# A change to a kernel

A Trainium2 kernel in Tile for eight cores. Each change is traced through the code before it is run; then its result is given, and at the end why.

## The inputs

From the reference program:

~~~python
kernel_name = 'mk_adj_resnorm_d2_adj_r2_97ec63'
~~~

The reference program's inputs, by name, type and shape, before any split over the cores:

~~~text
x: bfloat16 [4096, 512]
adj: bfloat16 [4096, 4096]
L0_gnn_key: bfloat16 [4096, 512]
L0_gnn_value: bfloat16 [4096, 512]
L0_gnn_Wq: bfloat16 [512, 512]
L0_gnn_bq: bfloat16 [512]
L0_gnn_Wk: bfloat16 [512, 512]
L0_gnn_bk: bfloat16 [512]
L0_gnn_Wv: bfloat16 [512, 512]
L0_gnn_bv: bfloat16 [512]
L0_gnn_Wm: bfloat16 [512, 512]
L0_gnn_bm: bfloat16 [512]
L1_gnn_W: bfloat16 [512, 512]
L1_gnn_b: bfloat16 [512]
~~~

## The kernel

This version passes the check below.

~~~python
import concourse.bass as bass
from concourse import mybir
from concourse.masks import make_identity
BF = mybir.dt.bfloat16
I16 = mybir.dt.int16
F32 = mybir.dt.float32
ACT = mybir.ActivationFunctionType
OP = mybir.AluOpType
GROUPS = [list(range(8))]
KB = 1024
BIG = 1.0e9
SCALE = 1.0 / (64.0 * BIG)
THR = 1.0e-5 / BIG
EPS = 1.0e-5
def input_shard_spec():
    rows = (("core_a", "core_b", "hbm"), None)
    return {"x": rows, "adj": rows}
def kernel(tc, ins, outs):
    nc = tc.nc
    out = outs[0]
    x, adj = ins["x"], ins["adj"]
    key, value = ins["L0_gnn_key"], ins["L0_gnn_value"]
    def kview(w):
        return w[:, :].rearrange("(k p) d -> p k d", p=128)
    arena = tc.tile_pool(name="arena", bufs=1)
    with arena as ar:
        def at(shape, dt, off_kb, name):
            return ar.tile(shape, dt, name=name, offset=int(off_kb * KB))
        keyT = at([128, 4, 4096], BF, 0, "keyT")
        val = at([128, 32, 512], BF, 32, "val")
        adjT = at([128, 32, 512], BF, 64, "adjT")
        Wq = at([128, 4, 512], BF, 96, "Wq")
        Wk = at([128, 4, 512], BF, 100, "Wk")
        Msb = at([128, 4, 512], BF, 104, "Msb")
        Wv = at([128, 4, 512], BF, 108, "Wv")
        qT = at([128, 4, 512], BF, 112, "qT")
        xn = at([128, 4, 512], BF, 116, "xn")
        G = at([128, 4, 512], BF, 120, "G")
        WT = at([128, 4, 512], BF, 124, "WT")
        WmT = at([128, 4, 512], BF, 128, "WmT")
        xT = at([128, 4, 512], BF, 132, "xT")
        warm = at([128, 512], BF, 143, "warm")
        zrow = at([128, 512], F32, 136, "zrow")
        brow = at([128, 512], BF, 138, "brow")
        bmrow = at([128, 512], BF, 139, "bmrow")
        ident = at([128, 128], BF, 140, "ident")
        bias16 = at([16, 128], BF, 140.25, "bias16")
        bcol = at([128, 16], BF, 140.5, "bcol")
        wc = at([128, 4], BF, 140.5625, "wc")
        bqw = at([128, 4], F32, 140.59375, "bqw")
        csb = at([128, 4], F32, 140.625, "csb")
        epsb = at([128, 1], F32, 140.65625, "epsb")
        bqB = at([128, 4, 128], BF, 141, "bqB")
        bvB = at([128, 4, 128], BF, 142, "bvB")
        wk_cm = tc.tile_pool(name="wk", bufs=2)
        pu_cm = tc.psum_pool(name="pu", bufs=1)
        ps_cm = tc.psum_pool(name="ps", bufs=2)
        wk = wk_cm.__enter__()
        pu = pu_cm.__enter__()
        ps = ps_cm.__enter__()
        nc.scalar.preload_act_table_set("natural_log_exp_and_others")
        nc.vector.memset(warm[:], 0.0)
        nc.vector.memset(epsb[:], EPS)
        wq, wkk = ins["L0_gnn_Wq"], ins["L0_gnn_Wk"]
        for k in range(4):
            nc.sync.dma_start(Wq[:, k, :], wq[k * 128:(k + 1) * 128, :])
            nc.scalar.dma_start(Wk[:, k, :], wkk[k * 128:(k + 1) * 128, :])
        for j, b in enumerate(("bq", "bk", "bv")):
            nc.gpsimd.dma_start(
                bias16[4 * j:4 * j + 4, :],
                ins["L0_gnn_" + b][:].rearrange("(k p) -> k p", p=128),
            )
        make_identity(nc, ident[:])
        nc.gpsimd.dma_start(bmrow[:], ins["L0_gnn_bm"][:].partition_broadcast(128))
        nc.gpsimd.dma_start(brow[:], ins["L1_gnn_b"][:].partition_broadcast(128))
        nc.sync.dma_start_transpose(xT[:], x[:, :])
        adjn = {}
        def load_adj(i, c):
            a = wk.tile([128, 1024], BF, name="adjn", bufs=5)
            nc.sync.dma_start(a[:], adj[i * 128:(i + 1) * 128, c * 1024:(c + 1) * 1024])
            adjn[i, c] = a
        def load_val(c):
            nc.sync.dma_start(
                val[:, c * 8:(c + 1) * 8, :],
                value[c * 1024:(c + 1) * 1024, :].rearrange("(k p) d -> p k d", p=128),
            )
        def load_adjT(c):
            nc.sync.dma_start_transpose(adjT[:, c * 4:(c + 1) * 4, :], adj[:, c * 512:(c + 1) * 512])
        for c in range(4):
            for h in range(2):
                lo = c * 1024 + h * 512
                nc.sync.dma_start_transpose(keyT[:, :, lo:lo + 512], key[lo:lo + 512, :])
            load_adj(0, c)
            load_adj(1, c)
        wp = pu.tile([128, 512], F32, name="e", tag="e")
        for _ in range(9):
            nc.tensor.matmul(wp[:], warm[:, 0:128], warm[:], start=True, stop=True)
        ms = [ps.tile([128, 2, 512], F32, name="s", tag="s") for _ in range(2)]
        for k in range(4):
            for i in range(4):
                nc.tensor.matmul(ms[i // 2][:, i % 2, :], Wq[:, k, i * 128:(i + 1) * 128], Wk[:, k, :], start=k == 0, stop=k == 3)
        for i in range(4):
            if i % 2:
                nc.vector.tensor_copy(Msb[:, i, :], ms[i // 2][:, i % 2, :])
            else:
                nc.scalar.copy(Msb[:, i, :], ms[i // 2][:, i % 2, :])
        pb = pu.tile([128, 1024], BF, name="tp", tag="tp")
        nc.tensor.transpose(pb[:, 0:12], bias16[0:12, :], ident[0:12, 0:12])
        nc.vector.tensor_copy(bcol[:, 0:12], pb[:, 0:12])
        for k in range(4):
            nc.gpsimd.tensor_copy(bqB[:, k, :], bcol[:, k:k + 1].to_broadcast([128, 128]))
            nc.gpsimd.tensor_copy(bvB[:, k, :], bcol[:, 8 + k:9 + k].to_broadcast([128, 128]))
        sm = pu.tile([128, 512], F32, name="u", tag="u", bufs=2)
        for i in range(4):
            for k in range(4):
                nc.tensor.matmul(sm[:, 4 + i:5 + i], Wk[:, k, i * 128:(i + 1) * 128], bcol[:, k:k + 1], start=k == 0, stop=k == 3)
        nc.vector.tensor_scalar(bqw[:], sm[:, 4:8], SCALE, None, OP.mult)
        qs = [ps.tile([128, 2, 512], F32, name="s", tag="s") for _ in range(2)]
        for i in range(4):
            q = qs[i // 2][:, i % 2, :]
            for k in range(4):
                nc.tensor.matmul(q, Msb[:, k, i * 128:(i + 1) * 128], xT[:, k, :], start=k == 0, stop=k == 3)
            if i % 2:
                nc.vector.tensor_scalar(qT[:, i, :], q, SCALE, bqw[:, i:i + 1], OP.mult, OP.add)
            else:
                nc.scalar.activation(qT[:, i, :], q, ACT.Identity, bias=bqw[:, i:i + 1], scale=SCALE)
        for i in range(4):
            for k in range(4):
                nc.tensor.matmul(sm[:, i:i + 1], Wq[:, k, i * 128:(i + 1) * 128], bcol[:, 4 + k:5 + k], start=k == 0, stop=k == 3)
        nc.vector.tensor_copy(wc[:], sm[:, 0:4])
        sc = pu.tile([128, 512], F32, name="u", tag="u", bufs=2)
        for i in range(4):
            for k in range(4):
                nc.tensor.matmul(sc[:, i:i + 1], xT[:, k, i * 128:(i + 1) * 128], wc[:, k:k + 1], start=k == 0, stop=False)
            for k in range(4):
                nc.tensor.matmul(sc[:, i:i + 1], bqB[:, k, :], bcol[:, 4 + k:5 + k], start=False, stop=k == 3)
        nc.vector.tensor_scalar(csb[:], sc[:, 0:4], SCALE, None, OP.mult)
        def prep_G():
            for i in range(4):
                g = pu.tile([128, 512], F32, name="e", tag="e")
                for k in range(4):
                    nc.tensor.matmul(g[:], Wv[:, k, i * 128:(i + 1) * 128], WmT[:, k, :], start=k == 0, stop=k == 3)
                nc.scalar.copy(G[:, i, :], g[:])
            z = pu.tile([128, 512], F32, name="e", tag="e")
            for k in range(4):
                nc.tensor.matmul(z[:], bvB[:, k, :], WmT[:, k, :], start=k == 0, stop=k == 3)
            nc.vector.tensor_add(zrow[:], z[:], bmrow[:])
        us, mxs, PTs, pr = {}, {}, {}, {}
        def start_scores(i):
            us[i] = wk.tile([128, 4096], BF, name="u", bufs=3)
            mxs[i] = wk.tile([128, 4], F32, name="mx", bufs=4)
        def scores(i, c):
            s = ps.tile([128, 1024], F32, name="s", tag="s")
            for h in range(2):
                for k in range(4):
                    lo = c * 1024 + h * 512
                    nc.tensor.matmul(
                        s[:, h * 512:(h + 1) * 512], qT[:, k, i * 128:(i + 1) * 128],
                        keyT[:, k, lo:lo + 512], start=k == 0, stop=k == 3)
            t = wk.tile([128, 1024], BF, name="t")
            if c == 0:
                nc.vector.scalar_tensor_tensor(t[:], s[:], csb[:, i:i + 1], adjn[i, c][:], OP.add, OP.mult)
            else:
                sb = wk.tile([128, 1024], BF, name="sb")
                nc.scalar.activation(sb[:], s[:], ACT.Identity, bias=csb[:, i:i + 1])
                nc.gpsimd.tensor_tensor(t[:], sb[:], adjn[i, c][:], OP.mult)
            hm = wk.tile([128, 1024], BF, name="hm")
            nc.vector.tensor_scalar(hm[:].bitcast(I16), t[:].bitcast(I16), 0x7FFF, None, OP.bitwise_and)
            nc.vector.tensor_scalar(hm[:], hm[:], THR, None, OP.is_lt)
            nc.vector.tensor_tensor_reduce(
                us[i][:, c * 1024:(c + 1) * 1024], t[:], hm[:], scale=BIG, scalar=-3.0e38,
                op0=OP.subtract, op1=OP.max, accum_out=mxs[i][:, c:c + 1])
        def softmax(i):
            u = us[i]
            nm = wk.tile([128, 1], F32, name="nm")
            mb = wk.tile([128, 1], BF, name="mb")
            nc.vector.tensor_reduce(mb[:], mxs[i][:], mybir.AxisListType.X, OP.max)
            nc.vector.tensor_scalar(nm[:], mb[:], -1.0, None, OP.mult)
            rs = wk.tile([128, 2], F32, name="rs")
            for c in range(2):
                sl = slice(c * 2048, (c + 1) * 2048)
                nc.scalar.activation(u[:, sl], u[:, sl], ACT.Exp, bias=nm[:], accum_out=rs[:, c:c + 1])
            r1 = wk.tile([128, 1], F32, name="r1")
            nc.vector.tensor_reduce(r1[:], rs[:], mybir.AxisListType.X, OP.add)
            ri = wk.tile([128, 1], F32, name="ri", bufs=4)
            nc.vector.reciprocal(ri[:], r1[:])
            pr[i] = ri
        def transpose_P(i):
            PT = wk.tile([128, 32, 128], BF, name="PT", bufs=2)
            for c in range(2):
                nc.sync.dma_start_transpose(PT[:, c * 16:(c + 1) * 16, :], us[i][:, c * 2048:(c + 1) * 2048])
            PTs[i] = PT
        def attend(i):
            acc = pu.tile([128, 512], F32, name="u", tag="u", bufs=2)
            for m in range(32):
                nc.tensor.matmul(acc[:], PTs[i][:, m, :], val[:, m, :], start=m == 0, stop=m == 31)
            return acc
        def layernorm(h, o):
            st = wk.tile([128, 6], F32, name="st")
            nc.vector.bn_stats(st[:], h)
            ag = wk.tile([128, 2], F32, name="ag")
            nc.vector.bn_aggr(ag[:], st[:])
            rl = wk.tile([128, 1], F32, name="rl")
            nc.scalar.activation(rl[:], ag[:, 1:2], ACT.Ln, bias=epsb[:])
            nc.scalar.activation(rl[:], rl[:], ACT.Exp, scale=-0.5)
            nc.vector.tensor_scalar(o, h, ag[:, 0:1], rl[:], OP.subtract, OP.mult)
        def transpose4(src):
            tp = pu.tile([128, 4, 128], BF, name="tp", tag="tp")
            for k in range(4):
                nc.tensor.transpose(tp[:, k, :], src[:, k * 128:(k + 1) * 128], ident[:])
            o = O4[n4[0] % 2]
            n4[0] += 1
            nc.vector.tensor_copy(o[:], tp[:])
            return o
        def epilogue(i, acc):
            un = UN
            nc.scalar.activation(un[:], acc[:], ACT.Copy, scale=pr[i][:])
            uT = transpose4(un)
            at_ = pu.tile([128, 512], F32, name="e", tag="e")
            for k in range(4):
                nc.tensor.matmul(at_[:], uT[:, k, :], G[:, k, :], start=k == 0, stop=k == 3)
            xz = XZ[i % 2]
            nc.gpsimd.tensor_tensor(xz[:], xn[:, i, :], zrow[:], OP.add)
            h1 = H1
            nc.vector.tensor_add(h1[:], at_[:], xz[:])
            layernorm(h1[:], xn[:, i, :])
            x1T = transpose4(xn[:, i, :])
            yp = pu.tile([128, 512], F32, name="e", tag="e")
            for k in range(4):
                nc.tensor.matmul(yp[:], x1T[:, k, :], WT[:, k, :], start=k == 0, stop=k == 3)
            y = YO[i % 2]
            nc.scalar.copy(y[:], yp[:])
            return y
        start_scores(0)
        start_scores(1)
        for c in range(4):
            scores(0, c)
            scores(1, c)
        softmax(0)
        softmax(1)
        for c in range(4):
            load_adj(2, c)
        nc.sync.dma_start_transpose(WmT[:], ins["L0_gnn_Wm"][:, :])
        nc.sync.dma_start(Wv[:], kview(ins["L0_gnn_Wv"]))
        load_val(0)
        load_val(1)
        start_scores(2)
        for c in range(4):
            scores(2, c)
        prep_G()
        for c in range(4):
            load_adj(3, c)
        softmax(2)
        transpose_P(0)
        load_val(2)
        load_val(3)
        transpose_P(1)
        start_scores(3)
        for c in range(4):
            scores(3, c)
        softmax(3)
        nc.sync.dma_start(xn[:], kview(x))
        nc.sync.dma_start_transpose(WT[:], ins["L1_gnn_W"][:, :])
        XZ = [at([128, 512], F32, 128 + 2 * j, f"XZ{j}") for j in range(2)]
        H1 = at([128, 512], F32, 132, "H1")
        UN = at([128, 512], BF, 134, "UN")
        YO = [at([128, 512], BF, 135, "YO0"), at([128, 512], BF, 142, "YO1")]
        O4 = [at([128, 4, 128], BF, 141, "O4a"), at([128, 4, 128], BF, 143, "O4b")]
        n4 = [0]
        acc = attend(0)
        transpose_P(2)
        for c in range(4):
            load_adjT(c)
        y0 = epilogue(0, acc)
        acc = attend(1)
        transpose_P(3)
        for c in range(4, 8):
            load_adjT(c)
        ps_cm.__exit__(None, None, None)
        pa_cm = tc.psum_pool(name="pa", bufs=1, reuse_waits="tile")
        pa = pa_cm.__enter__()
        Y = [at([128, 8, 512], BF, (96, 104, 0, 8)[i], f"Y{i}") for i in range(4)]
        ys = [y0, None, None, None]
        with tc.collective(replica_groups=GROUPS, shared_outs=[t[:] for t in Y], sems=4) as cc:
            for i in range(4):
                if i == 1:
                    ys[i] = epilogue(i, acc)
                elif i > 1:
                    acc = attend(i)
                    ys[i] = epilogue(i, acc)
                inc = cc.remote_dma_broadcast_einops(Y[i][:], ys[i][:], remote_sem=cc.sems[i], repeat="R p f -> S p R f")
                cc.wait_inc(cc.sems[i], inc, acquire=[Y[i][:]])
        accs = [pa.tile([128, 512], F32, name=f"acc{i}") for i in range(4)]
        def agg(i, j):
            for r in range(8):
                nc.tensor.matmul(accs[i][:], adjT[:, r * 4 + j, i * 128:(i + 1) * 128], Y[j][:, r, :],
                                 start=j == 0 and r == 0, stop=j == 3 and r == 7)
        def finish(i):
            z = XZ[i % 2]
            nc.vector.tensor_add(z[:], accs[i][:], brow[:])
            h = H1
            nc.vector.scalar_tensor_tensor(h[:], z[:], 0.0, xn[:, i, :], OP.max, OP.add)
            o = YO[i % 2]
            layernorm(h[:], o[:])
            return o
        O = [at([128, 8, 512], BF, (16, 24, 32, 40)[i], f"O{i}") for i in range(4)]
        ov = out[:, :].rearrange("(r j p) d -> j p r d", r=8, j=4, p=128)
        for i in (0, 1):
            for j in (0, 1, 2):
                agg(i, j)
        with tc.collective(replica_groups=GROUPS, shared_outs=[t[:] for t in O], sems=4) as cc:
            for i in range(4):
                for j in range(4):
                    if i > 1 or j == 3:
                        agg(i, j)
                o = finish(i)
                inc = cc.remote_dma_broadcast_einops(O[i][:], o[:], remote_sem=cc.sems[i], repeat="R p f -> S p R f")
                cc.wait_inc(cc.sems[i], inc, acquire=[O[i][:]])
                nc.sync.dma_start(ov[i], O[i][:])
        pa_cm.__exit__(None, None, None)
        pu_cm.__exit__(None, None, None)
        wk_cm.__exit__(None, None, None)
~~~

## The check

Each version is built for the chip and then run in the instruction-level simulator with its race detector on. The run must end, and the outputs must be finite and agree with the reference within bounds. A version can fail by a data race, a semaphore race, a deadlock, NaN or inf, wrong values, a read of memory that it has not written, or a refusal by the build. The simulator fills memory that was never written with NaN and refuses most reads of bytes that still belong to an earlier tile. Tile gives a tile its slot at its first write; tiles of one tag take their slots in the order in which the code first writes them, while other ready work may be reordered; a deadlock over slots is found when the kernel is built.

## Change 1, to the kernel above

~~~diff
--- before.py
+++ after.py
@@ -1,5 +1,6 @@
 import concourse.bass as bass
 from concourse import mybir
+from concourse.libnrt import PhysicalAddress, get_dma_mask_from_physical, logical_to_physical_core_id
 from concourse.masks import make_identity
 BF = mybir.dt.bfloat16
 I16 = mybir.dt.int16
@@ -8,6 +9,7 @@
 OP = mybir.AluOpType
 GROUPS = [list(range(8))]
 KB = 1024
+PE, POOL = mybir.EngineType.PE, mybir.EngineType.Pool
 BIG = 1.0e9
 SCALE = 1.0 / (64.0 * BIG)
 THR = 1.0e-5 / BIG
@@ -58,6 +60,8 @@
         wk = wk_cm.__enter__()
         pu = pu_cm.__enter__()
         ps = ps_cm.__enter__()
+        order_cm = tc.manual_schedule(engines={PE})
+        order_cm.__enter__()
         nc.scalar.preload_act_table_set("natural_log_exp_and_others")
         nc.vector.memset(warm[:], 0.0)
         nc.vector.memset(epsb[:], EPS)
@@ -71,8 +75,6 @@
                 ins["L0_gnn_" + b][:].rearrange("(k p) -> k p", p=128),
             )
         make_identity(nc, ident[:])
-        nc.gpsimd.dma_start(bmrow[:], ins["L0_gnn_bm"][:].partition_broadcast(128))
-        nc.gpsimd.dma_start(brow[:], ins["L1_gnn_b"][:].partition_broadcast(128))
         nc.sync.dma_start_transpose(xT[:], x[:, :])
         adjn = {}
         def load_adj(i, c):
@@ -93,10 +95,14 @@
             load_adj(0, c)
             load_adj(1, c)
         wp = pu.tile([128, 512], F32, name="e", tag="e")
-        for _ in range(9):
+        for _ in range(5):
             nc.tensor.matmul(wp[:], warm[:, 0:128], warm[:], start=True, stop=True)
         ms = [ps.tile([128, 2, 512], F32, name="s", tag="s") for _ in range(2)]
+        pb = pu.tile([128, 1024], BF, name="tp", tag="tp")
         for k in range(4):
+            if k == 3:
+                nc.tensor.transpose(pb[:, 0:12], bias16[0:12, :], ident[0:12, 0:12])
+                nc.vector.tensor_copy(bcol[:, 0:12], pb[:, 0:12])
             for i in range(4):
                 nc.tensor.matmul(ms[i // 2][:, i % 2, :], Wq[:, k, i * 128:(i + 1) * 128], Wk[:, k, :], start=k == 0, stop=k == 3)
         for i in range(4):
@@ -104,30 +110,28 @@
                 nc.vector.tensor_copy(Msb[:, i, :], ms[i // 2][:, i % 2, :])
             else:
                 nc.scalar.copy(Msb[:, i, :], ms[i // 2][:, i % 2, :])
-        pb = pu.tile([128, 1024], BF, name="tp", tag="tp")
-        nc.tensor.transpose(pb[:, 0:12], bias16[0:12, :], ident[0:12, 0:12])
-        nc.vector.tensor_copy(bcol[:, 0:12], pb[:, 0:12])
+        sm = pu.tile([128, 512], F32, name="u", tag="u", bufs=2)
+        for i in range(4):
+            for k in range(4):
+                nc.tensor.matmul(sm[:, 4 + i:5 + i], Wk[:, k, i * 128:(i + 1) * 128], bcol[:, k:k + 1], start=k == 0, stop=k == 3)
+        nc.vector.tensor_scalar(bqw[:], sm[:, 4:8], SCALE, None, OP.mult)
+        for i in range(4):
+            for k in range(4):
+                nc.tensor.matmul(sm[:, i:i + 1], Wq[:, k, i * 128:(i + 1) * 128], bcol[:, 4 + k:5 + k], start=k == 0, stop=k == 3)
+        nc.vector.tensor_copy(wc[:], sm[:, 0:4])
         for k in range(4):
             nc.gpsimd.tensor_copy(bqB[:, k, :], bcol[:, k:k + 1].to_broadcast([128, 128]))
             nc.gpsimd.tensor_copy(bvB[:, k, :], bcol[:, 8 + k:9 + k].to_broadcast([128, 128]))
-        sm = pu.tile([128, 512], F32, name="u", tag="u", bufs=2)
-        for i in range(4):
-            for k in range(4):
-                nc.tensor.matmul(sm[:, 4 + i:5 + i], Wk[:, k, i * 128:(i + 1) * 128], bcol[:, k:k + 1], start=k == 0, stop=k == 3)
-        nc.vector.tensor_scalar(bqw[:], sm[:, 4:8], SCALE, None, OP.mult)
         qs = [ps.tile([128, 2, 512], F32, name="s", tag="s") for _ in range(2)]
+        for k in range(4):
+            for i in range(4):
+                nc.tensor.matmul(qs[i // 2][:, i % 2, :], Msb[:, k, i * 128:(i + 1) * 128], xT[:, k, :], start=k == 0, stop=k == 3)
         for i in range(4):
             q = qs[i // 2][:, i % 2, :]
-            for k in range(4):
-                nc.tensor.matmul(q, Msb[:, k, i * 128:(i + 1) * 128], xT[:, k, :], start=k == 0, stop=k == 3)
             if i % 2:
                 nc.vector.tensor_scalar(qT[:, i, :], q, SCALE, bqw[:, i:i + 1], OP.mult, OP.add)
             else:
                 nc.scalar.activation(qT[:, i, :], q, ACT.Identity, bias=bqw[:, i:i + 1], scale=SCALE)
-        for i in range(4):
-            for k in range(4):
-                nc.tensor.matmul(sm[:, i:i + 1], Wq[:, k, i * 128:(i + 1) * 128], bcol[:, 4 + k:5 + k], start=k == 0, stop=k == 3)
-        nc.vector.tensor_copy(wc[:], sm[:, 0:4])
         sc = pu.tile([128, 512], F32, name="u", tag="u", bufs=2)
         for i in range(4):
             for k in range(4):
@@ -136,16 +140,17 @@
                 nc.tensor.matmul(sc[:, i:i + 1], bqB[:, k, :], bcol[:, 4 + k:5 + k], start=False, stop=k == 3)
         nc.vector.tensor_scalar(csb[:], sc[:, 0:4], SCALE, None, OP.mult)
         def prep_G():
-            for i in range(4):
-                g = pu.tile([128, 512], F32, name="e", tag="e")
+            for i in range(5):
+                tag = ("e", "u", "u", "e", "u")[i]
+                g = pu.tile([128, 512], F32, name=tag, tag=tag, bufs=2 if tag == "u" else 1)
                 for k in range(4):
-                    nc.tensor.matmul(g[:], Wv[:, k, i * 128:(i + 1) * 128], WmT[:, k, :], start=k == 0, stop=k == 3)
-                nc.scalar.copy(G[:, i, :], g[:])
-            z = pu.tile([128, 512], F32, name="e", tag="e")
-            for k in range(4):
-                nc.tensor.matmul(z[:], bvB[:, k, :], WmT[:, k, :], start=k == 0, stop=k == 3)
-            nc.vector.tensor_add(zrow[:], z[:], bmrow[:])
-        us, mxs, PTs, pr = {}, {}, {}, {}
+                    lhsT = Wv[:, k, i * 128:(i + 1) * 128] if i < 4 else bvB[:, k, :]
+                    nc.tensor.matmul(g[:], lhsT, WmT[:, k, :], start=k == 0, stop=k == 3)
+                if i < 4:
+                    nc.scalar.copy(G[:, i, :], g[:])
+                else:
+                    nc.vector.tensor_add(zrow[:], g[:], bmrow[:])
+        us, mxs, PTs, pr, nms, rss = {}, {}, {}, {}, {}, {}
         def start_scores(i):
             us[i] = wk.tile([128, 4096], BF, name="u", bufs=3)
             mxs[i] = wk.tile([128, 4], F32, name="mx", bufs=4)
@@ -158,7 +163,7 @@
                         s[:, h * 512:(h + 1) * 512], qT[:, k, i * 128:(i + 1) * 128],
                         keyT[:, k, lo:lo + 512], start=k == 0, stop=k == 3)
             t = wk.tile([128, 1024], BF, name="t")
-            if c == 0:
+            if c == i:
                 nc.vector.scalar_tensor_tensor(t[:], s[:], csb[:, i:i + 1], adjn[i, c][:], OP.add, OP.mult)
             else:
                 sb = wk.tile([128, 1024], BF, name="sb")
@@ -170,40 +175,45 @@
             nc.vector.tensor_tensor_reduce(
                 us[i][:, c * 1024:(c + 1) * 1024], t[:], hm[:], scale=BIG, scalar=-3.0e38,
                 op0=OP.subtract, op1=OP.max, accum_out=mxs[i][:, c:c + 1])
-        def softmax(i):
-            u = us[i]
-            nm = wk.tile([128, 1], F32, name="nm")
+        def row_max(i):
+            nms[i] = wk.tile([128, 1], F32, name="nm")
+            rss[i] = wk.tile([128, 4], F32, name="rs")
             mb = wk.tile([128, 1], BF, name="mb")
             nc.vector.tensor_reduce(mb[:], mxs[i][:], mybir.AxisListType.X, OP.max)
-            nc.vector.tensor_scalar(nm[:], mb[:], -1.0, None, OP.mult)
-            rs = wk.tile([128, 2], F32, name="rs")
+            nc.vector.tensor_scalar(nms[i][:], mb[:], -1.0, None, OP.mult)
+        def exps(i, c):
+            sl = slice(c * 1024, (c + 1) * 1024)
+            nc.scalar.activation(us[i][:, sl], us[i][:, sl], ACT.Exp, bias=nms[i][:], accum_out=rss[i][:, c:c + 1])
+        def row_sum(i):
+            r1 = wk.tile([128, 1], F32, name="r1")
+            nc.vector.tensor_reduce(r1[:], rss[i][:], mybir.AxisListType.X, OP.add)
+            pr[i] = wk.tile([128, 1], F32, name="ri", bufs=4)
+            nc.vector.reciprocal(pr[i][:], r1[:])
+        def transpose_P(i):
+            PTs[i] = wk.tile([128, 32, 128], BF, name="PT", bufs=2)
             for c in range(2):
-                sl = slice(c * 2048, (c + 1) * 2048)
-                nc.scalar.activation(u[:, sl], u[:, sl], ACT.Exp, bias=nm[:], accum_out=rs[:, c:c + 1])
-            r1 = wk.tile([128, 1], F32, name="r1")
-            nc.vector.tensor_reduce(r1[:], rs[:], mybir.AxisListType.X, OP.add)
-            ri = wk.tile([128, 1], F32, name="ri", bufs=4)
-            nc.vector.reciprocal(ri[:], r1[:])
-            pr[i] = ri
-        def transpose_P(i):
-            PT = wk.tile([128, 32, 128], BF, name="PT", bufs=2)
-            for c in range(2):
-                nc.sync.dma_start_transpose(PT[:, c * 16:(c + 1) * 16, :], us[i][:, c * 2048:(c + 1) * 2048])
-            PTs[i] = PT
+                nc.sync.dma_start_transpose(PTs[i][:, c * 16:(c + 1) * 16, :], us[i][:, c * 2048:(c + 1) * 2048])
         def attend(i):
             acc = pu.tile([128, 512], F32, name="u", tag="u", bufs=2)
+            accu[i] = acc
             for m in range(32):
                 nc.tensor.matmul(acc[:], PTs[i][:, m, :], val[:, m, :], start=m == 0, stop=m == 31)
-            return acc
-        def layernorm(h, o):
-            st = wk.tile([128, 6], F32, name="st")
-            nc.vector.bn_stats(st[:], h)
+                yield
+        def take(filler, n):
+            for _ in range(n):
+                if next(filler, 0) == 0:
+                    return
+        def norm_scale(st, o, h):
             ag = wk.tile([128, 2], F32, name="ag")
-            nc.vector.bn_aggr(ag[:], st[:])
+            nc.vector.bn_aggr(ag[:], st)
             rl = wk.tile([128, 1], F32, name="rl")
             nc.scalar.activation(rl[:], ag[:, 1:2], ACT.Ln, bias=epsb[:])
             nc.scalar.activation(rl[:], rl[:], ACT.Exp, scale=-0.5)
             nc.vector.tensor_scalar(o, h, ag[:, 0:1], rl[:], OP.subtract, OP.mult)
+        def layernorm(h, o):
+            st = wk.tile([128, 6], F32, name="st")
+            nc.vector.bn_stats(st[:], h)
+            norm_scale(st[:], o, h)
         def transpose4(src):
             tp = pu.tile([128, 4, 128], BF, name="tp", tag="tp")
             for k in range(4):
@@ -212,53 +222,60 @@
             n4[0] += 1
             nc.vector.tensor_copy(o[:], tp[:])
             return o
-        def epilogue(i, acc):
+        def epilogue(i, filler):
             un = UN
-            nc.scalar.activation(un[:], acc[:], ACT.Copy, scale=pr[i][:])
+            nc.scalar.activation(un[:], accu[i][:], ACT.Copy, scale=pr[i][:])
+            take(filler, 4)
             uT = transpose4(un)
+            take(filler, 3)
             at_ = pu.tile([128, 512], F32, name="e", tag="e")
             for k in range(4):
                 nc.tensor.matmul(at_[:], uT[:, k, :], G[:, k, :], start=k == 0, stop=k == 3)
-            xz = XZ[i % 2]
-            nc.gpsimd.tensor_tensor(xz[:], xn[:, i, :], zrow[:], OP.add)
             h1 = H1
-            nc.vector.tensor_add(h1[:], at_[:], xz[:])
+            nc.vector.tensor_add(h1[:], at_[:], XZ[i % 2][:])
             layernorm(h1[:], xn[:, i, :])
+            take(filler, 14)
             x1T = transpose4(xn[:, i, :])
+            take(filler, 3)
             yp = pu.tile([128, 512], F32, name="e", tag="e")
             for k in range(4):
                 nc.tensor.matmul(yp[:], x1T[:, k, :], WT[:, k, :], start=k == 0, stop=k == 3)
-            y = YO[i % 2]
-            nc.scalar.copy(y[:], yp[:])
-            return y
+            nc.scalar.copy(YO[i % 2][:], yp[:])
+        def skip_sum(i):
+            nc.gpsimd.tensor_tensor(XZ[i % 2][:], xn[:, i, :], zrow[:], OP.add)
         start_scores(0)
         start_scores(1)
         for c in range(4):
             scores(0, c)
             scores(1, c)
-        softmax(0)
-        softmax(1)
-        for c in range(4):
-            load_adj(2, c)
+        row_max(0)
+        row_max(1)
+        load_adj(2, 0)
+        load_adj(2, 1)
+        nc.sync.dma_start(Wv[:], kview(ins["L0_gnn_Wv"]))
         nc.sync.dma_start_transpose(WmT[:], ins["L0_gnn_Wm"][:, :])
-        nc.sync.dma_start(Wv[:], kview(ins["L0_gnn_Wv"]))
+        nc.gpsimd.dma_start(bmrow[:], ins["L0_gnn_bm"][:].partition_broadcast(128))
+        nc.gpsimd.dma_start(brow[:], ins["L1_gnn_b"][:].partition_broadcast(128))
+        load_adj(2, 2)
+        load_adj(2, 3)
         load_val(0)
         load_val(1)
         start_scores(2)
         for c in range(4):
             scores(2, c)
-        prep_G()
-        for c in range(4):
-            load_adj(3, c)
-        softmax(2)
+            exps(0, c)
+        row_sum(0)
         transpose_P(0)
         load_val(2)
         load_val(3)
+        prep_G()
+        for c in range(4):
+            exps(1, c)
+        row_sum(1)
+        row_max(2)
+        for c in range(4):
+            load_adj(3, c)
         transpose_P(1)
-        start_scores(3)
-        for c in range(4):
-            scores(3, c)
-        softmax(3)
         nc.sync.dma_start(xn[:], kview(x))
         nc.sync.dma_start_transpose(WT[:], ins["L1_gnn_W"][:, :])
         XZ = [at([128, 512], F32, 128 + 2 * j, f"XZ{j}") for j in range(2)]
@@ -267,56 +284,81 @@
         YO = [at([128, 512], BF, 135, "YO0"), at([128, 512], BF, 142, "YO1")]
         O4 = [at([128, 4, 128], BF, 141, "O4a"), at([128, 4, 128], BF, 143, "O4b")]
         n4 = [0]
-        acc = attend(0)
+        accu = {}
+        f = attend(0)
+        take(f, 32)
+        for c in range(4):
+            exps(2, c)
+        row_sum(2)
+        start_scores(3)
+        for c in range(4):
+            scores(3, c)
+        row_max(3)
         transpose_P(2)
-        for c in range(4):
+        for c in range(2):
             load_adjT(c)
-        y0 = epilogue(0, acc)
-        acc = attend(1)
+        skip_sum(0)
+        for c in range(4):
+            exps(3, c)
+        row_sum(3)
+        f = attend(1)
+        epilogue(0, f)
+        take(f, 32)
+        skip_sum(1)
         transpose_P(3)
-        for c in range(4, 8):
+        for c in range(2, 8):
             load_adjT(c)
         ps_cm.__exit__(None, None, None)
         pa_cm = tc.psum_pool(name="pa", bufs=1, reuse_waits="tile")
         pa = pa_cm.__enter__()
+        accs = [pa.tile([128, 512], F32, name=f"acc{i}") for i in range(4)]
+        def agg(i, j, first, last):
+            for r in range(8):
+                nc.tensor.matmul(accs[i][:], adjT[:, r * 4 + j, i * 128:(i + 1) * 128], Y[j][:, r, :],
+                                 start=first and r == 0, stop=last and r == 7)
+                yield
+        def early_agg():
+            for j in range(2):
+                for i in range(4):
+                    yield from agg(i, j, j == 0, False)
         Y = [at([128, 8, 512], BF, (96, 104, 0, 8)[i], f"Y{i}") for i in range(4)]
-        ys = [y0, None, None, None]
         with tc.collective(replica_groups=GROUPS, shared_outs=[t[:] for t in Y], sems=4) as cc:
             for i in range(4):
-                if i == 1:
-                    ys[i] = epilogue(i, acc)
-                elif i > 1:
-                    acc = attend(i)
-                    ys[i] = epilogue(i, acc)
-                inc = cc.remote_dma_broadcast_einops(Y[i][:], ys[i][:], remote_sem=cc.sems[i], repeat="R p f -> S p R f")
+                inc = cc.remote_dma_broadcast_einops(Y[i][:], YO[i % 2][:], remote_sem=cc.sems[i], repeat="R p f -> S p R f")
                 cc.wait_inc(cc.sems[i], inc, acquire=[Y[i][:]])
-        accs = [pa.tile([128, 512], F32, name=f"acc{i}") for i in range(4)]
-        def agg(i, j):
-            for r in range(8):
-                nc.tensor.matmul(accs[i][:], adjT[:, r * 4 + j, i * 128:(i + 1) * 128], Y[j][:, r, :],
-                                 start=j == 0 and r == 0, stop=j == 3 and r == 7)
+                if i < 3:
+                    f = attend(i + 2) if i < 2 else early_agg()
+                    epilogue(i + 1, f)
+                    if i < 2:
+                        skip_sum(i + 2)
+                    take(f, 64)
         def finish(i):
             z = XZ[i % 2]
             nc.vector.tensor_add(z[:], accs[i][:], brow[:])
             h = H1
             nc.vector.scalar_tensor_tensor(h[:], z[:], 0.0, xn[:, i, :], OP.max, OP.add)
-            o = YO[i % 2]
-            layernorm(h[:], o[:])
-            return o
+            layernorm(h[:], YO[i % 2][:])
         O = [at([128, 8, 512], BF, (16, 24, 32, 40)[i], f"O{i}") for i in range(4)]
         ov = out[:, :].rearrange("(r j p) d -> j p r d", r=8, j=4, p=128)
-        for i in (0, 1):
-            for j in (0, 1, 2):
-                agg(i, j)
         with tc.collective(replica_groups=GROUPS, shared_outs=[t[:] for t in O], sems=4) as cc:
             for i in range(4):
                 for j in range(4):
-                    if i > 1 or j == 3:
-                        agg(i, j)
-                o = finish(i)
-                inc = cc.remote_dma_broadcast_einops(O[i][:], o[:], remote_sem=cc.sems[i], repeat="R p f -> S p R f")
-                cc.wait_inc(cc.sems[i], inc, acquire=[O[i][:]])
-                nc.sync.dma_start(ov[i], O[i][:])
+                    if j > 1:
+                        take(agg(i, j, False, j == 3), 9)
+                finish(i)
+                for arm in tc.SwitchCoreId([POOL, mybir.EngineType.SP], n=256):
+                    rank = arm.logical % 8
+                    dst = logical_to_physical_core_id(arm.logical - rank, arm.node_id_4, trn_type="TRN2")
+                    pa0 = PhysicalAddress.from_phys(dst)
+                    masks = [get_dma_mask_from_physical(
+                        logical_to_physical_core_id(arm.logical - rank + r, arm.node_id_4, trn_type="TRN2"), dst)
+                        for r in range(8)]
+                    cc.remote_dma(O[i][:, rank, :], YO[i % 2][:], remote_sem=cc.sems[i],
+                                  pid=pa0.pnc, routing_id=pa0.rid, dma_engine_mask=masks[rank])
+                    if rank == 0:
+                        cc.wait_inc(cc.sems[i], sum(bin(m).count("1") for m in masks), acquire=[O[i][:]])
+                        nc.sync.dma_start(ov[i], O[i][:])
+        order_cm.__exit__(None, None, None)
         pa_cm.__exit__(None, None, None)
         pu_cm.__exit__(None, None, None)
         wk_cm.__exit__(None, None, None)
~~~

### Trace

1. The diff in order.
- Imports and `PE, POOL`; `tc.manual_schedule(engines={PE})` opened after the pools and closed before `pa_cm` exits.
- `bmrow` and `brow` loads moved behind `row_max(1)`.
- Warm matmuls 9 to 5; `pb` transpose moved before k=3 of the `ms` loop.
- `sm` columns 4..7, then 0..3, then the `bqB`/`bvB` copies; `qs` loop becomes k-outer.
- `prep_G` uses tags e, u, u, e, u.
- `c == i` picks the DVE path in `scores`.
- `softmax` splits into `row_max`, `exps` (four 1024-column pieces, `rs` [128,4]) and `row_sum`.
- `attend` becomes a generator; `epilogue` takes filler matmuls; `skip_sum` is hoisted; loads are reordered.
- `accs` moves ahead of the first collective, and the `early_agg` matmuls are issued inside it.
- The last broadcast becomes `cc.remote_dma` to core 0 inside `tc.SwitchCoreId`; only rank 0 waits and stores.

2. Accumulation groups in the head. `ms[i // 2][:, i % 2, :]` is 512 fp32, or 2 KiB, so the four i values own four banks. With k outermost, each bank sees one start (k=0) and one stop (k=3). `qs` has the same shape. The `pb` transpose goes to the separate `tp` bank, so it cannot clear bits in the open `ms` groups; the Trainium skill states that a start clears only its own 2 KiB bank in the written quadrants. `sm` opens eight column groups in one bank one after another; each closes before the next starts, and clearing bits leaves finished data intact.

3. Is each PSUM slot free under a fixed PE order? Banks: e 1, tp 1, u 2, s 2×2, total 8. Tag u is first written as sm, sc, g1, g2, z, acc0, acc1, acc2, acc3. g1 needs sm's reads by `bqw` and `wc`; g2 needs `csb`; z needs the ACT copy of g1; acc0 needs the copy of g2; acc1 needs `zrow`. None of these readers waits for later PE work. acc2 is first written in `epilogue(1, f)` after the `un` activation for `accu[1]` is traced, and needs acc0's slot, whose reader is `un` in `epilogue(0)`. Tag e goes wp, g0, g3, at_, yp, each with a reader ahead of the next write. No cycle appears.

4. Generators. `yield` gives None and `next(filler, 0) == 0` is false until exhaustion. `f = attend(0); take(f, 32)` runs m=0..31, including the stop. `epilogue(0, f)` with attend(1) reads `accu[0]`, set on the first next; it takes 4+3+14+3 = 24, and `take(f, 32)` issues the last 8. `epilogue(1, f)` reads `accu[1]`, complete by then. The same holds for attend(2) and attend(3). `early_agg` has 2·4·8 = 64 matmuls: 24 in `epilogue(3, f)`, 40 in `take(f, 64)`. `take(agg(...), 9)` issues 8 matmuls and then ends.

5. Softmax tiles. nm and rs have two buffers. nm2 is written in `row_max(2)`, after all `exps(0, c)` that free nm0; nm3 needs `exps(1, c)`, also earlier. rs2 is first written by `exps(2, 0)`, after `row_sum(0)`. The four `accum_out` columns fill the [128,4] tile before `row_sum` reads it. `us[3]` needs `us[0]` free; `transpose_P(0)` is traced before `scores(3, c)`. PT2 needs attend(0) finished, and `take(f, 32)` precedes `transpose_P(2)`; PT3 follows all of attend(1). The adjn tiles (five slots) are loaded in the order in which scores use them: 2,0..2,3, then 3,0..3,3.

6. Could attend(1), interleaved in PE order, wait on something behind it? It needs PT1 from `exps(1, c)`, whose inputs come from scores(1), long before. scores(3) stands behind attend(0) on PE, while attend(0) needs only PT0 and `val`, loaded earlier. That order is acyclic.

7. Moved reads and overlaid bytes. XZ at 128..132 KiB overlays `WmT`; `skip_sum(0)` comes after `prep_G`, its last reader. H1, UN and YO0 overlay `xT`, last read for `sc`. O4a overlays `bqB`, YO1 overlays `bvB`, O4b overlays `warm`; all were last read before the epilogues. `skip_sum(2)` writes XZ0 after `epilogue(0)` read it, and reads `xn[:, 2, :]` before `epilogue(2)` replaces that slice. `skip_sum(3)` comes after `epilogue(2)` and before `epilogue(3)`. `bmrow` is loaded before `prep_G`, `brow` before `finish`.

8. The first collective. Sends read `YO[i % 2]`: trip 0 sends y0, then `epilogue(1)` writes YO1; trip 1 sends y1, then `epilogue(2)` overwrites YO0, a local dependency on send 0. At trip 2 `early_agg` reads Y[0] and Y[1], both already named in `acquire=[Y[i][:]]`. Do peers deadlock, since send 3 now sits behind these matmuls? Sends 0 and 1 of every core depend on no `early_agg` matmul, so they always arrive. Each acc is started at j=0, r=0 in its own bank and continued at j=2 and 3; stop is at j=3, r=7.

9. The last collective. Each rank sends [128,512] from `YO[i % 2]` to `O[i][:, rank, :]` on the core `arm.logical - rank`, rank 0 of its group of eight. Eight disjoint slices fill O[i] there. The wait is `sum(bin(m).count("1") for m in masks)`: each sender passes `masks[rank]`, and the sum covers all eight, the self-send included. Each trip has its own `cc.sems[i]`, so another trip's increments cannot fill the count. The store follows `acquire` in the same arm. `finish(i + 2)` overwrites `YO[i % 2]` after a send inside an arm; that is a tile access to be ordered by its completion. How SwitchCoreId merges arm dependencies is not printed.

10. O overlays 16..48 KiB: half of `keyT` and half of `val`, last read by scores(3) and attend(3). Entry readiness of rank 0 is kept by `shared_outs`. Rank 0's wait needs only sends that depend on no result of this collective.

11. Ranks 1..7 no longer write `out`. Whether the check reads every core's copy is not shown; the printed lines make rank 0's copy complete. If every copy were read, the others would be unwritten.

12. Weighing: no printed line yields a fault. The riskiest new access is rank 0's read of O[i]; it is closed by `cc.wait_inc(cc.sems[i], sum(...), acquire=[O[i][:]])`. What remains open is the handling of the switch arms and of the outputs on the other ranks. The forecast is a pass.

Verdict before the run: it passes the check (chance of passing: 73 in 100).

### Result

The version passed the check.

## Why change 1 passed

A near version read memory that it had not written, or went out of bounds:

~~~text
concourse.bass_interp.WorkerFailure: Worker process crashed during simulation: 2 (exit code 1), 4 (exit code 1), 5 (exit code 1), 6 (exit code 1), 7 (exit code 1), 8 (exit code 1)
Worker 2 raised RuntimeError: Attempt to read data for sbuf tensor O0_1070 (id: 148) accessed memory that's potentially conflicting with
- keyT_97 (line 30, id: 6)
(The other workers' errors are in this exception's `raised`, and on stderr.)
~~~

From that version to this one:

~~~diff
--- before.py
+++ after.py
@@ -347,5 +347,5 @@
                         take(agg(i, j, False, j == 3), 9)
                 finish(i)
-                for arm in tc.SwitchCoreId([POOL], n=256):
+                for arm in tc.SwitchCoreId([POOL, mybir.EngineType.SP], n=256):
                     rank = arm.logical % 8
                     dst = logical_to_physical_core_id(arm.logical - rank, arm.node_id_4, trn_type="TRN2")
@@ -358,5 +358,5 @@
                     if rank == 0:
                         cc.wait_inc(cc.sems[i], sum(bin(m).count("1") for m in masks), acquire=[O[i][:]])
-                nc.sync.dma_start(ov[i], O[i][:])
+                        nc.sync.dma_start(ov[i], O[i][:])
         order_cm.__exit__(None, None, None)
         pa_cm.__exit__(None, None, None)
~~~

The easiest break was the final store. `cc.remote_dma(O[i][:, rank, :], ...)` pushes every rank's slice to `arm.logical - rank`, so only rank 0 receives anything in O. On ranks 1 to 7 nothing writes O, and its 16..48 KiB still belong to keyT and val. In this version `nc.sync.dma_start(ov[i], O[i][:])` stands under `if rank == 0:`, with SP listed in `tc.SwitchCoreId([POOL, mybir.EngineType.SP], n=256)`, so no other rank reads O.

On rank 0, `cc.wait_inc` executes nothing itself. It makes this core's later reads of `O[i][:]` wait for the announced count, here the sum over all eight senders' masks. The store is such a read.

In the near version the store stood after the join, on every core. The message shows worker 2 reading O0 while the bytes still belonged to keyT, and six workers crashed; O0 starts at 16 KiB, inside keyT's 0..32 KiB. The deciding rule, refusal of a read of bytes that an earlier tile still owns, comes from the check and the message. The parent kernel could store on every core because its broadcast filled O everywhere.

On a chip. No chip run of this version is shown, and a pass in the simulator leaves that open.

The trace in hindsight. The forecast was right. Step 9 decided it: eight slices fill O[i] on rank 0, and the store shares that arm with the acquire. Step 11 saw that the other ranks no longer write `out`, but no step said that a store outside the arm would read keyT bytes there. One statement is false, without effect on the verdict: step 3 gives every tile of tag e a reader, but nothing reads `wp`; its slot only has to wait for the five warm matmuls that write it. Recounted: 24 filler matmuls per epilogue, 64 in `early_agg`, eight PSUM banks. The pass settles step 11's doubt: the check accepts `out` being written by rank 0 alone. It also shows that the switch arms ran without a reported race. Step 9's ordering of the send against `finish(i + 2)` and step 10's "kept by `shared_outs`" rested on behaviour not printed.

To carry over. When a broadcast to all cores becomes a push to one core, check that every later read of the destination buffer is confined to that core, and that the engine issuing the read is listed in the switch.
